# Reordering the paired batch pipeline over the SP, ACT and DVE queues, with the residual add moved into its own pair, and splitting the slot one-hot into two halves

A Trainium2 kernel in raw Bass, reviewed for correctness before it was run.

## The reference

~~~python
import numpy as np
import jax
import jax.numpy as jnp
def _softmax(x, axis=-1):
    return jax.nn.softmax(x, axis=axis)
def _gelu(x):
    return jax.nn.gelu(x, approximate=True)
def _silu(x):
    return jax.nn.silu(x)
def _sigmoid(x):
    return jax.nn.sigmoid(x)
def _layernorm(x, axis=-1, eps=1e-05):
    m = jnp.mean(x, axis=axis, keepdims=True)
    v = jnp.var(x, axis=axis, keepdims=True)
    return (x - m) / jnp.sqrt(v + eps)
def _scatter_add(tgt, idx, src, axis=0):
    return tgt.at[idx].add(src)
def _segment_sum(src, seg, n):
    return jax.ops.segment_sum(src, seg, n)
kernel_name = 'mk_prb_d1_jaxref_r4_eb16c9'
def setup_inputs(seed: int=0):
    np.random.seed(seed)
    _w = jnp.asarray
    def _L0_attn_setup():
        import jax, jax.numpy as jnp
        import numpy as np
        D_MODEL = 256
        STATE_DIM = 64
        BATCH = 4
        SEQ_LEN = 1024
        key = jax.random.key(seed)
        k_u, k_B, k_C = jax.random.split(key, 3)
        u = jax.random.normal(k_u, (BATCH, SEQ_LEN, D_MODEL), dtype=jnp.float32)
        log_lambda = jnp.linspace(2.94, 4.6, STATE_DIM, dtype=jnp.float32)
        B_w = jax.random.normal(k_B, (STATE_DIM, D_MODEL), dtype=jnp.float32) / np.sqrt(D_MODEL)
        C_w = jax.random.normal(k_C, (D_MODEL, STATE_DIM), dtype=jnp.float32) / np.sqrt(STATE_DIM)
        D = jnp.ones((D_MODEL,), dtype=jnp.float32)
        return {'u': u, 'log_lambda': log_lambda, 'B_w': B_w, 'C_w': C_w, 'D': D}
    _L0_attn_in = _L0_attn_setup()
    def _L0_ffn_setup():
        import jax, jax.numpy as jnp
        import numpy as np
        B, S, D, E, F = (4, 512, 256, 8, 1024)
        MIN_CAPACITY = 4
        def _make_waff():
            g = D // E
            scale = E / D
            w = np.zeros((E, D), np.float32)
            for i in range(E):
                w[i, i * g:(i + 1) * g] = scale
            return jnp.asarray(w)
        key = jax.random.key(seed)
        ks = jax.random.split(key, 6)
        inputs = jax.random.normal(ks[0], (B, S, D), dtype=jnp.float32)
        W1 = jax.random.normal(ks[1], (E, D, F), dtype=jnp.float32) * (1.0 / np.sqrt(D))
        b1 = jnp.zeros((E, F), dtype=jnp.float32)
        W2 = jax.random.normal(ks[2], (E, F, D), dtype=jnp.float32) * (1.0 / np.sqrt(F))
        b2 = jnp.zeros((E, D), dtype=jnp.float32)
        return {'inputs': inputs, 'waff': _make_waff(), 'W1': W1, 'b1': b1, 'W2': W2, 'b2': b2, 'affinity_threshold': jnp.float32(0.5)}
    _L0_ffn_in = _L0_ffn_setup()
    _d = {'L0_attn_u': _L0_attn_in['u'], 'L0_attn_log_lambda': _L0_attn_in['log_lambda'], 'L0_attn_B_w': _L0_attn_in['B_w'], 'L0_attn_C_w': _L0_attn_in['C_w'], 'L0_attn_D': _L0_attn_in['D'], 'L0_ffn_waff': _L0_ffn_in['waff'], 'L0_ffn_W1': _L0_ffn_in['W1'], 'L0_ffn_b1': _L0_ffn_in['b1'], 'L0_ffn_W2': _L0_ffn_in['W2'], 'L0_ffn_b2': _L0_ffn_in['b2'], 'L0_ffn_affinity_threshold': _L0_ffn_in['affinity_threshold']}
    _x0 = _d['L0_attn_u']
    _d['L0_attn_u'] = jax.random.normal(jax.random.fold_in(jax.random.key(seed), 1), (16, 512, 256), dtype=_x0.dtype)
    del _x0
    return _d
def reference(L0_attn_u, L0_attn_log_lambda, L0_attn_B_w, L0_attn_C_w, L0_attn_D, L0_ffn_waff, L0_ffn_W1, L0_ffn_b1, L0_ffn_W2, L0_ffn_b2, L0_ffn_affinity_threshold):
    def _L0_attn_ref(u, log_lambda, B_w, C_w, D):
        import jax, jax.numpy as jnp
        import numpy as np
        D_MODEL = 256
        STATE_DIM = 64
        BATCH = 4
        SEQ_LEN = 1024
        batch, seq_len, d = u.shape
        Bu = jnp.einsum('bld,nd->bln', u, B_w)
        lam = jax.nn.sigmoid(log_lambda)
        t = jnp.arange(seq_len, dtype=lam.dtype)
        kernel = lam[None, :] ** t[:, None]
        fft_len = 1
        while fft_len < 2 * seq_len:
            fft_len *= 2
        K_hat = jnp.fft.rfft(kernel, n=fft_len, axis=0)
        Bu_hat = jnp.fft.rfft(Bu, n=fft_len, axis=1)
        h_hat = K_hat[None, :, :] * Bu_hat
        h = jnp.fft.irfft(h_hat, n=fft_len, axis=1)[:, :seq_len, :]
        y = jnp.einsum('bln,dn->bld', h, C_w) + D * u
        return y
    def _L0_ffn_ref(inputs, waff, W1, b1, W2, b2, affinity_threshold):
        import jax, jax.numpy as jnp
        import numpy as np
        B, S, D, E, F = (4, 512, 256, 8, 1024)
        MIN_CAPACITY = 4
        def _make_waff():
            g = D // E
            scale = E / D
            w = np.zeros((E, D), np.float32)
            for i in range(E):
                w[i, i * g:(i + 1) * g] = scale
            return jnp.asarray(w)
        num = jnp.einsum('bsd,ed->bse', inputs, waff)
        x_norm = jnp.linalg.norm(inputs, axis=-1, keepdims=True)
        w_norm = jnp.linalg.norm(waff, axis=-1)
        aff = num / (x_norm * w_norm[None, None, :] + 1e-09)
        router_probs = jax.nn.softmax(aff, axis=-1)
        cap = jnp.floor(S * jax.nn.sigmoid(aff.mean() - affinity_threshold)).astype(jnp.int32)
        cap = jnp.minimum(jnp.maximum(cap, MIN_CAPACITY), S)
        tcr = jax.nn.one_hot(jnp.argmax(router_probs, axis=-1), E, dtype=inputs.dtype)
        order = jnp.argsort(-aff, axis=1)
        ranks = jnp.argsort(order, axis=1)
        ecr = (ranks < cap).astype(inputs.dtype)
        dispatch = tcr * ecr
        masks = jnp.moveaxis(dispatch, -1, 0)
        def body(acc, expert):
            W1e, b1e, W2e, b2e, me = expert
            xi = inputs * me[..., None]
            h = jax.nn.gelu(xi @ W1e + b1e, approximate=False)
            return (acc + (h @ W2e + b2e), None)
        out, _ = jax.lax.scan(body, jnp.zeros_like(inputs), (W1, b1, W2, b2, masks))
        return out
    x = L0_attn_u
    xn = _layernorm(x, axis=-1)
    x = x + _L0_attn_ref(xn, L0_attn_log_lambda, L0_attn_B_w, L0_attn_C_w, L0_attn_D) + _L0_ffn_ref(xn, L0_ffn_waff, L0_ffn_W1, L0_ffn_b1, L0_ffn_W2, L0_ffn_b2, L0_ffn_affinity_threshold)
    return x
_drawn_inputs = setup_inputs
def setup_inputs(seed=0):
    import zlib
    import numpy as np
    out = dict(_drawn_inputs(seed))
    spreads = {'L0_attn_D': (1.0, 0.2), 'L0_ffn_b1': (0.0, 0.302), 'L0_ffn_b2': (0.0, 0.1)}
    factors = {}
    for name, (base, spread) in spreads.items():
        noise = np.random.default_rng([zlib.crc32(name.encode()), seed]).standard_normal(out[name].shape)
        drawn = base * np.exp(spread * noise) if base else spread * noise
        out[name] = jnp.asarray(drawn.astype(out[name].dtype))
    for name, factor in factors.items():
        out[name] = (out[name] * factor).astype(out[name].dtype)
    return out
~~~

## The kernel before

This version passed the check below.

Parts that the change does not touch are left out, as marked.

~~~python
import concourse.bass as bass
from concourse import mybir
from contextlib import ExitStack
F32 = mybir.dt.float32
F16 = mybir.dt.float16
I32 = mybir.dt.int32
ACT = mybir.ActivationFunctionType
ALU = mybir.AluOpType
AX = mybir.AxisListType
RMAX = bass.bass_isa.ReduceOp.max
P = 128
def moe_ssm_kernel(nc, u, log_lambda, B_w, C_w, D_w, waff, W1, b1, W2, b2, threshold, out, xn_dram, base_dram, num_dram):
    B, S, D = u.shape
    N = B_w.shape[0]
    E, _, F = W1.shape
    Q = S // P
    T = B * Q
    TOKENS = B * S
    K = D // P
    C = F // P
    W = 2 * P
    NT = TOKENS // W + E - 1
    NS = 2 * NT
    PAIRS = B // 2
    UW = K * F
    assert N == 64 and B * E == P and K * F == C * D
    EPS = 1e-5
    XS = 2.0 ** 11
    NEAR = -(2.0 ** -25)
# ... lines 30 to 36 left out
    with ExitStack() as ctx:
        def sb(name, cols, dt=F32, rows=P):
            return ctx.enter_context(nc.sbuf_tensor(name, [rows, cols], dt))
        def sem(name):
            return ctx.enter_context(nc.semaphore(name))
# ... lines 42 to 51 left out
        NE = N + E
# ... lines 53 to 88 left out
        QD = Q * D
# ... lines 90 to 109 left out
        TE = T * E
# ... lines 111 to 126 left out
        HW = C * W
# ... lines 128 to 138 left out
        def psum(name, cols):
            return ctx.enter_context(nc.psum_tensor(name, [P, cols], F32))
# ... lines 141 to 152 left out
        CQ = C // 4
        QW = CQ * W
# ... lines 155 to 177 left out
        PARAMS = 10 * 16
        PEEL = 4
        assert NT % 2 == 1
        @block.sync
        def _(sp):
            def load(dst, src):
                sp.dma_start(dst, src).then_inc(s["params_in"], 16)
            load(st_b, B_w)
            load(st_c[:, :, 0, :], C_w.rearrange("(k p) n -> p k n", p=P))
# ... lines 187 to 189 left out
            load(st_b2, b2)
            load(lam[0:N, 0:1], log_lambda)
            load(lam[N:2 * N, 0:1], log_lambda)
            load(d_bc[:, :], D_w.partition_broadcast(P))
            load(thr_bc[:, :], threshold.partition_broadcast(P))
            for n in range(2, 4):
                sp.dma_start(xb[n], u_q[n]).then_inc(x_in[n], 16)
            def number(v, top):
                return v if isinstance(v, int) else sp.snap(v, min_val=0, max_val=top)
            def rows_out(bat, n, pair):
                b = number(bat, B - 1)
                done = bat + 1 if isinstance(bat, int) else sp.snap(bat + 1)
                sp.wait_ge(s["xn_ok"], done)
                sp.dma_start(xn_q[bass.ds(b, 1)].rearrange("a p q d -> (a p) q d"), xnb[n % 2]).then_inc(xn_out[n % 2], 16)
            def base_rows_out(bat, n):
                b = number(bat, B - 1)
                done = bat + 1 if isinstance(bat, int) else sp.snap(bat + 1)
                sp.wait_ge(s["base_ok"], done)
                sp.dma_start(base_q[bass.ds(b, 1)].rearrange("a p q d -> (a p) q d"), xb[n]).then_inc(base_out[n], 16)
            def rows_in(bat, n, left):
                b = number(bat, B - 1)
                left = left if isinstance(left, int) else sp.snap(left)
                sp.wait_ge(base_out[n], left)
                sp.dma_start(xb[n], u_q[bass.ds(b, 1)].rearrange("a p q d -> (a p) q d")).then_inc(x_in[n], 16)
            def num_out(bat, h):
                b = number(bat, B - 1)
                done = bat + 1 if isinstance(bat, int) else sp.snap(bat + 1)
                sp.wait_ge(s["num_ok"], done)
                sp.dma_start(num_q[bass.ds(b, 1)].rearrange("a e s -> (a e) s"), hs[h][N:NE, :]).then_inc(s[f"num_out{h}"], 16)
            def weights_in(e, w, cut_before):
                e_, n = number(e, E - 1), cut_before[1]
                done = cut_before[0] if isinstance(cut_before[0], int) else sp.snap(cut_before[0])
                sp.wait_ge(s["wlo_ok"], done)
                src = (w1_v if w == 0 else w2_v)[bass.ds(e_, 1)].rearrange("a p k f -> (a p) k f")
                sp.dma_start(raw[n].rearrange("p (k f) -> p k f", k=K if w == 0 else C), src).then_inc(w_in[n], 16)
            def turn(i, first=False, last=False):
                for pr in range(2):
                    for h in range(2):
                        rows_out(i * 4 + (2 * pr + h), 2 * pr + h, None)
                    m = 2 - 2 * pr
                    if not (first and pr == 0):
                        for h in range(2):
                            base_rows_out(i * 4 + (2 * pr - 2 + h), m + h)
                        if not (last and pr == 1):
                            for h in range(2):
                                rows_in(i * 4 + (2 * pr + 2 + h), m + h, i * 16 + 16 * pr)
                    for h in range(2):
                        num_out(i * 4 + (2 * pr + h), h)
                    if not last:
                        for w in range(2):
                            weights_in(i * 2 + (pr + 2), w, (i * 4 + (2 * pr + w + 1), 2 * pr + w))
            turn(0, first=True)
            with sp.Fori(1, PAIRS // 2 - 1) as i:
                turn(i)
            turn(PAIRS // 2 - 1, last=True)
            for h in range(2):
                sp.wait_ge(s[f"num_out{h}"], 16 * (B // 2))
            sp.wait_ge(s["bu_ok"], B)
            sp.dma_start(num_rows, num_dram).then_inc(s["num_back"], 16)
            for h in range(2):
                base_rows_out(B - 2 + h, 2 + h)
        @block.gpsimd
        def _(pool):
            g = nc.gpsimd
            link_n = [0]
            def link(ins):
                link_n[0] += 1
                ins.then_inc(s["r_pool"], 1)
                pool.wait_ge(s["r_pool"], link_n[0])
            link(g.memset(ident[:], 1.0))
            link(g.affine_select(out=ident[:], in_=ident[:], compare_op=ALU.is_equal, fill=0.0, base=0,
                                 pattern=[[-1, P]], channel_multiplier=1))
            link(g.memset(ones[:], 1.0))
            link(g.iota(iota_i[:], [[1, P]], base=0, channel_multiplier=0))
            link(g.tensor_copy(iota_f[:], iota_i[:]))
            link(g.iota(iota_i[:, 0:1], [[0, 1]], base=1, channel_multiplier=1))
            g.tensor_copy(pcol[:, 0:1], iota_i[:, 0:1]).then_inc(s["consts"], 1)
            pool.wait_ge(s["consts"], 1)
            def gate(before):
                wait(pool, s["gates"], before)
                g.tensor_tensor(cnt[:, 5:6], ones[:, 0:1], ones[:, 0:1], ALU.add).then_inc(s["gates"], 1)
            def weight_bound(uu, n):
                pool.wait_ge(s["wsum_ok"], uu + 1)
                gate(uu)
                g.partition_all_reduce(wmax[:, n:n + 1], wsum[:, n:n + 1], P, RMAX).then_inc(s["wmax_ok"], 1)
            def turn(i, last=False):
                for pr in range(2):
                    for h in range(2):
                        n = 2 * pr + h
                        bat = i * 4 + n
                        pool.wait_ge(s["xn_ok"], bat + 1)
                        wait(pool, s["dx_ok"], bat * 2)
                        g.tensor_tensor(dxn, xnb[h], d_bc[:].rearrange("p (a d) -> p a d", a=1).to_broadcast([P, Q, D]),
                                        ALU.mult).then_inc(s["dx_ok"], 1)
                        pool.wait_ge(s["dx_ok"], i * 8 + (2 * n + 1))
                        g.tensor_tensor(xb[n], xb[n], dxn, ALU.add).then_inc(s["dx_ok"], 1)
                    if not (last and pr == 1):
                        for w in range(2):
                            weight_bound(i * 4 + (2 * pr + 2 + w), 2 - 2 * pr + w)
            pool.wait_ge(s["params_in"], PARAMS)
            pool.wait_ge(s["pe_const"], 4)
            pool.wait_ge(s["b1_max"], 1)
            g.partition_all_reduce(small[:, 56:64], small[:, 48:56], P, RMAX).then_inc(s["b1_bound"], 1)
            for w in range(2):
                weight_bound(w, w)
            turn(0)
            with pool.Fori(1, PAIRS // 2 - 1) as i:
                turn(i)
            turn(PAIRS // 2 - 1, last=True)
            gx, gb, sc = [s["gx0"], s["gx1"]], [s["gb0"], s["gb1"]], [s["sc0"], s["sc1"]]
            for n in range(2):
                pool.wait_ge(xn_out[n], 16 * (B // 2))
            for n in range(4):
                pool.wait_ge(base_out[n], 16 * (B // 4))
            link(g.tensor_copy(ones16, ones[:]))
            link(g.iota(iota_i[:, 0:T], [[1, Q], [Q, B]], base=0, channel_multiplier=0))
            link(g.tensor_copy(tnum, iota_i[:, 0:T]))
            g.affine_select(out=tri16, in_=ones16, compare_op=ALU.is_gt, fill=0.0, base=0,
                            pattern=[[1, P]], channel_multiplier=-1).then_inc(s["tri_ok"], 1)
            pool.wait_ge(s["e_ok"], 1)
            for quarter in range(4):
                ts = slice(quarter * T // 4, (quarter + 1) * T // 4)
                g.tensor_tensor(v16[:, 1, ts, :], e16[:, ts, :],
                                tnum[:, ts].rearrange("p (t a) -> p t a", a=1).to_broadcast([P, T // 4, NS]),
                                ALU.mult).then_inc(s["tile_no_ok"], 1)
            pool.wait_ge(s["idx_ok"], 1)
            for p in range(2):
                g.memset(xg[p], 0.0).then_inc(s["cleared"], 1)
            pool.wait_ge(s["cleared"], 2)
            bound = pool.to_reg(TOKENS - 1)
            def is_tile(j):
                return not isinstance(j, int) or 0 <= j < NT
            def step(m, r, gate_no):
                t_out, t_base = m - 5, m - 3
                if is_tile(m):
                    wait(pool, s["f_xt"], m - 1)
                    gate(gate_no)
                    g.tensor_copy(idx_x[:, 2 * r:2 * r + 2], idx_all[:, bass.ds(m * 2, 2)]).then_inc(s["ix"], 1)
                    pool.wait_ge(s["ix"], m + 1)
                    gate(gate_no + 1)
                    gate_no = gate_no + 2
                    for h in range(2):
                        g.indirect_dma_start(out=xg[r % 2][:, h * D:(h + 1) * D], out_offset=None, in_=xn_dram,
                                             in_offset=bass.IndirectOffsetOnAxis(
                                                 ap=idx_x[:, 2 * r + h:2 * r + h + 1], axis=0),
                                             bounds_check=bound, oob_is_err=False).then_inc(gx[r % 2], 16)
                rb = (r + 1) % 4
                if is_tile(t_out):
                    pool.wait_ge(s["f_o"], t_out + 1)
                    gate(gate_no)
                    gate_no = gate_no + 1
                if isinstance(m, int) and m == 3:
                    pool.wait_ge(s["mtok_ok"], 1)
                    g.tensor_tensor(e16, e16, mtok.rearrange("p (t a) -> p t a", a=1).to_broadcast([P, T, NS]),
                                    ALU.mult).then_inc(s["kept_e_ok"], 1)
                    pool.wait_ge(s["mask_ok"], 1)
                    for p in range(2):
                        g.memset(bg[p], 0.0).then_inc(s["cleared"], 1)
                    pool.wait_ge(s["cleared"], 4)
                if is_tile(t_base):
                    g.tensor_copy(idx_b[:, 2 * rb:2 * rb + 2], idx_all[:, bass.ds(t_base * 2, 2)]).then_inc(s["ib"], 1)
                if is_tile(t_out):
                    ro = (r + 3) % 4
                    for h in range(2):
                        g.indirect_dma_start(out=out_rows,
                                             out_offset=bass.IndirectOffsetOnAxis(
                                                 ap=idx_b[:, 2 * ro + h:2 * ro + h + 1], axis=0),
                                             in_=og[ro % 2][:, h * D:(h + 1) * D], in_offset=None,
                                             bounds_check=bound, oob_is_err=False).then_inc(sc[ro % 2], 16)
                if is_tile(t_base):
                    pool.wait_ge(s["ib"], t_base + 1)
                    gate(gate_no)
                    gate_no = gate_no + 1
                    for h in range(2):
                        g.indirect_dma_start(out=bg[rb % 2][:, h * D:(h + 1) * D], out_offset=None, in_=base_dram,
                                             in_offset=bass.IndirectOffsetOnAxis(
                                                 ap=idx_b[:, 2 * rb + h:2 * rb + h + 1], axis=0),
                                             bounds_check=bound, oob_is_err=False).then_inc(gb[rb % 2], 16)
                return gate_no
            gates = B
# ... lines 370 to 377 left out
            for p in range(2):
                pool.wait_ge(sc[p], 32 * ((NT + 1 - p) // 2))
        @block.scalar
        def _(act):
# ... lines 382 to 394 left out
            def deviation(pair, pr):
                act.wait_ge(s["stats"], pair + 1)
                a.activation(rstd[pr], ve[pr], ACT.Sqrt).then_inc(s["std"], 1)
            def high_parts(pair, pr):
                act.wait_ge(s["wscale_ok"], pair + 1)
                for w in range(2):
                    uu = pair * 2 + w
                    a.activation(whi[:, bass.ds(uu * UW, UW)], raw[2 * pr + w], ACT.Copy,
                                 scale=scale_w[:, bass.ds(uu, 1)]).then_inc(s["whi_ok"], 1)
            def weight_sums(pair, pr, loads):
                for w in range(2):
                    n = 2 * pr + w
# ... lines 407 to 409 left out
            def turn(i, first=False, last=False):
                for pr in range(2):
                    pair = i * 2 + pr
                    if not (first and pr == 0):
                        high_parts(pair, pr)
                    for h in range(2):
                        for k in range(K):
                            m = (2 * pr + h) * K + k
                            act.wait_ge(s["xt_ok"], i * (4 * K) + (m + 1))
                            if not (first and pr == 0):
                                act.wait_ge(s["bu_ok"], i * 4 + (2 * pr + h - 1))
                            a.copy(xnt[h][:, k, :], ps_t[:, k * S:(k + 1) * S]).then_inc(s["xt_out"], 1)
                    for h in range(2):
                        act.wait_ge(s["bu_ok"], i * 4 + (2 * pr + h + 1))
                        if not (first and pr == 0):
                            act.wait_ge(s[f"num_out{h}"], i * 32 + 16 * pr)
                        a.copy(hs[h][N:NE, :], bu_bank[h][N:NE, :]).then_inc(s["num_ok"], 1)
                    if first and pr == 0:
                        high_parts(pair, pr)
                    if not (last and pr == 1):
                        weight_sums(pair + 1, 1 - pr, i * 16 + 16 * (1 + pr))
                        deviation(pair + 1, 1 - pr)
            deviation(0, 0)
            weight_sums(0, 0, 16)
            turn(0, first=True)
            with act.Fori(1, PAIRS // 2 - 1) as i:
                turn(i)
            turn(PAIRS // 2 - 1, last=True)
            act.wait_ge(s["xnorm_ok"], 1)
            a.activation(sq0, xnorm, ACT.Sqrt).then_inc(s["xroot_ok"], 1)
# ... lines 440 to 476 left out
            act.wait_ge(s["idx_ok"], 1)
            def step(j, p):
                split_x(j + 1, 1 - p)
                hidden(j)
# ... lines 481 to 488 left out
        def _(pe):
# ... lines 490 to 500 left out
            t.transpose(ps_g[:, 64:64 + E * C], st_b1, ident[0:E * C, 0:E * C]).then_inc(s["pe_const"], 1)
            t.matmul(ps_g[:, 128:128 + D], ones[0:E, :], st_b2, start=True, stop=True).then_inc(s["pe_const"], 1)
            pe.wait_ge(s["dve_const"], 1)
            for k in range(K):
                last = t.matmul(ps_g[:, 0:E], ones[:], watsq[:, k * E:(k + 1) * E], start=(k == 0), stop=(k == K - 1))
            last.then_inc(s["pe_const"], 1)
            def turn(i):
                for pr in range(2):
                    pair = i * 2 + pr
                    for h in range(2):
                        bat = i * 4 + (2 * pr + h)
                        pe.wait_ge(s["xn_ok"], bat + 1)
                        for k in range(K):
                            if not (isinstance(i, int) and i == 0 and pr == 0 and h == 0):
                                pe.wait_ge(s["xt_out"], bat * K + (k + 1 - K))
                            for q in range(Q):
                                last = t.transpose(ps_t[:, k * S + q * P:k * S + (q + 1) * P],
                                                   xnb[h][:, q, k * P:(k + 1) * P], ident[:])
                            last.then_inc(s["xt_ok"], 1)
                    for h in range(2):
                        bat = i * 4 + (2 * pr + h)
                        pe.wait_ge(s["xt_out"], bat * K + K)
                        if not (isinstance(i, int) and i == 0 and pr == 0):
                            pe.wait_ge(s["scan_ok"], bat - 1)
                            pe.wait_ge(s["num_ok"], bat - 1)
                        for k in range(K):
                            last = t.matmul(bu_bank[h][0:NE, :], bwk[:, k, :], xnt[h][:, k, :],
                                            start=(k == 0), stop=(k == K - 1))
                        last.then_inc(s["bu_ok"], 1)
                    for h in range(2):
                        bat = i * 4 + (2 * pr + h)
                        if not (isinstance(i, int) and i == 0 and pr == 0):
                            pe.wait_ge(s["base_ok"], bat - 1)
                        pe.wait_ge(s["scan_ok"], bat + 1)
                        for q in range(Q):
                            last = t.matmul(y_bank(h, q), hs[h][0:N, q * P:(q + 1) * P], ct[0:N, :],
# ... lines 537 to 540 left out
            with pe.Fori(1, PAIRS // 2) as i:
                turn(i)
            pe.wait_ge(s["num_back"], 16)
            pe.wait_ge(s["scan_ok"], B)
            pe.wait_ge(s["num_ok"], B)
# ... lines 546 to 560 left out
            for q in range(Q):
                t.transpose(ps_t[:, q * P:(q + 1) * P], aff[:, q * P:(q + 1) * P], ident[:])
            t.matmul(ps_t[:, S:S + 1], ones[:], small[:, 16:17], start=True, stop=True).then_inc(s["aff_t"], 1)
            pe.wait_ge(s["gb_ok"], 1)
            pe.wait_ge(s["base_ok"], B)
# ... lines 566 to 568 left out
            t.matmul(ps_s[:, 0:TE], tri16, oh16, start=True, stop=True)
            t.matmul(ps_bu[:, 0:TE], ones16, oh16, start=True, stop=True).then_inc(s["counts_ok"], 1)
            for e in range(1, E):
                masked(e)
# ... lines 573 to 634 left out
            pe.wait_ge(s["g_out"], E)
            def step(j, p, k):
                rows_t(j + 1, 1 - p, k + p)
                up(j, p)
# ... lines 639 to 654 left out
        def _(dve):
# ... lines 656 to 661 left out
            def power_of_two(dst, src, n, exps):
# ... lines 663 to 665 left out
                link(v.tensor_scalar(dst.bitcast(I32), exps, 23, None, ALU.logical_shift_left))
            def stats_of(pair, nb, first):
                pr = nb // 2
                for h in range(2):
                    n = nb + h
                    if isinstance(pair, int):
                        dve.wait_ge(x_in[n], 16 * (pair // 2 + 1))
                    else:
                        dve.wait_ge(x_in[n], first)
                    for q in range(Q):
                        c = (h * Q + q) * 6
                        last = v.bn_stats(stats[:, c:c + 6], xb[n][:, q, :])
                last.then_inc(s["r_dve2"], 1)
                dve.wait_ge(s["r_dve2"], pair * 2 + 1)
                v.memset(cnt[:, 4:5], 0.0)
                for c in range(2 * Q):
                    last = v.bn_aggr(mv[pr][:, 2 * c:2 * c + 2], stats[:, c * 6:(c + 1) * 6])
                last.then_inc(s["r_dve2"], 1)
                dve.wait_ge(s["r_dve2"], pair * 2 + 2)
                v.tensor_scalar(ve[pr], mv[pr].rearrange("p (t m) -> p t m", m=2)[:, :, 1],
                                EPS, None, ALU.add).then_inc(s["stats"], 1)
            def rstd_of(pair, pr):
                r_ = rstd[pr]
                v_ = ve[pr]
                nw = s["newton"]
                dve.wait_ge(s["std"], pair + 1)
                v.reciprocal(r_, r_).then_inc(nw, 1)
                dve.wait_ge(nw, pair * 5 + 1)
                v.tensor_tensor(newt[:, :], r_, r_, ALU.mult).then_inc(nw, 1)
                dve.wait_ge(nw, pair * 5 + 2)
                v.tensor_tensor(newt[:, :], newt[:, :], v_, ALU.mult).then_inc(nw, 1)
                dve.wait_ge(nw, pair * 5 + 3)
                v.tensor_scalar(newt[:, :], newt[:, :], -0.5, 1.5, ALU.mult, ALU.add).then_inc(nw, 1)
                dve.wait_ge(nw, pair * 5 + 4)
                v.tensor_tensor(r_, r_, newt[:, :], ALU.mult).then_inc(nw, 1)
                dve.wait_ge(nw, pair * 5 + 5)
                v.tensor_tensor(newt[:, :], mv[pr].rearrange("p (t m) -> p t m", m=2)[:, :, 1], r_,
                                ALU.mult).then_inc(s["ratio_c"], 1)
                dve.wait_ge(s["ratio_c"], pair + 1)
                v.tensor_tensor(ratio_all[:, bass.ds(pair * (2 * Q), 2 * Q)], newt[:, :], r_, ALU.mult)
            def weight_scales(pair, pr):
                ws = s["wchain"]
                dve.wait_ge(s["wmax_ok"], pair * 2 + 2)
                ex = exp_w[:, bass.ds(pair * 2, 2)]
                v.tensor_scalar(ex, wmax[:, 2 * pr:2 * pr + 2].bitcast(I32), 23, None,
                                ALU.logical_shift_right).then_inc(ws, 1)
                dve.wait_ge(ws, pair * 3 + 1)
                v.tensor_scalar(ex, ex, -1.0, 268.0, ALU.mult, ALU.add).then_inc(ws, 1)
                dve.wait_ge(ws, pair * 3 + 2)
                v.tensor_scalar(ex, ex, 250.0, 4.0, ALU.min, ALU.max).then_inc(ws, 1)
                dve.wait_ge(ws, pair * 3 + 3)
                v.tensor_scalar(scale_w[:, bass.ds(pair * 2, 2)].bitcast(I32), ex, 23, None,
                                ALU.logical_shift_left).then_inc(s["wscale_ok"], 1)
            def low_part(pair, pr, w):
                uu = pair * 2 + w
                dve.wait_ge(s["whi_ok"], uu + 1)
                v.scalar_tensor_tensor(out=wlo[:, bass.ds(uu * UW, UW)], in0=raw[2 * pr + w],
                                       scalar=scale_w[:, bass.ds(uu, 1)], in1=whi[:, bass.ds(uu * UW, UW)],
                                       op0=ALU.mult, op1=ALU.subtract).then_inc(s["wlo_ok"], 1)
            def add_y(bat, n):
                dve.wait_ge(s["y_ok"], bat + 1)
                dve.wait_ge(s["dx_ok"], bat * 2 + 2)
                xf = xb[n].rearrange("p q d -> p (q d)")
                if n % 2 == 0:
                    v.tensor_tensor(xf, ps_y[:, :], xf, ALU.add).then_inc(s["base_ok"], 1)
                else:
                    v.tensor_tensor(xf[:, 0:2 * D], ps_s[:, 0:2 * D], xf[:, 0:2 * D], ALU.add)
                    v.tensor_tensor(xf[:, 2 * D:4 * D], ps_g[:, 0:2 * D], xf[:, 2 * D:4 * D],
                                    ALU.add).then_inc(s["base_ok"], 1)
            def turn(i, first=False, last=False):
                for pr in range(2):
                    pair = i * 2 + pr
                    for h in range(2):
                        n = 2 * pr + h
                        bat = i * 4 + n
                        if not (first and pr == 0):
                            dve.wait_ge(s["xt_ok"], (bat - 1) * K)
                            dve.wait_ge(s["dx_ok"], (bat - 2) * 2 + 1)
                            dve.wait_ge(xn_out[h], pair * 16)
                        for q in range(Q):
                            tt = h * Q + q
                            ins = v.tensor_scalar(xnb[h][:, q, :], xb[n][:, q, :], mv[pr][:, 2 * tt:2 * tt + 1],
                                                  rstd[pr][:, tt:tt + 1], ALU.subtract, ALU.mult)
                        ins.then_inc(s["xn_ok"], 1)
                    if not (first and pr == 0):
                        for h in range(2):
                            add_y(i * 4 + (2 * pr - 2 + h), 2 - 2 * pr + h)
                    if first and pr == 0:
                        weight_scales(0, 0)
                    else:
                        low_part(pair, pr, 0)
                    for h in range(2):
                        dve.wait_ge(s["bu_ok"], i * 4 + (2 * pr + h + 1))
                        v.tensor_tensor_scan(hs[h][0:N, :], lam_c[0:N, :].to_broadcast([N, S]), bu_bank[h][0:N, :], 0.0,
                                             ALU.mult, ALU.add).then_inc(s["scan_ok"], 1)
                    if first and pr == 0:
                        low_part(pair, pr, 0)
                    low_part(pair, pr, 1)
                    if not (last and pr == 1):
                        stats_of(pair + 1, 2 * (1 - pr), i * 16 + 16 * (1 + pr))
                        weight_scales(pair + 1, 1 - pr)
                        rstd_of(pair + 1, 1 - pr)
            stats_of(0, 0, None)
            dve.wait_ge(s["pe_const"], 2)
            v.tensor_copy(bwk[:, :, 0:N], ps_s[:, 0:K * N].rearrange("p (k n) -> p k n", k=K))
            v.tensor_copy(ct[:, :], ps_s[:, 128:128 + D])
            link(v.tensor_copy(bwk[:, :, N:NE], ps_s[:, 384:384 + K * E].rearrange("p (k n) -> p k n", k=K)))
            v.tensor_tensor(watsq.rearrange("p (k n) -> p k n", k=K), bwk[:, :, N:NE], bwk[:, :, N:NE], ALU.mult).then_inc(s["dve_const"], 1)
            dve.wait_ge(s["pe_const"], 5)
            dve.wait_ge(s["act_const"], 1)
            link(v.tensor_scalar(lam[:, 2:3], lam[:, 1:2], 1.0, None, ALU.add))
# ... lines 777 to 779 left out
            v.tensor_copy(c_bc[:, :], ps_g[:, 128:128 + D])
            link(v.tensor_scalar(small[:, 8:16], small[:, 0:8], 1e-30, None, ALU.max))
            link(v.reciprocal(small[:, 24:32], small[:, 8:16]))
            link(v.tensor_tensor(small[:, 32:40], small[:, 24:32], ps_g[:, 0:E], ALU.mult))
            link(v.tensor_tensor(small[:, 8:16], small[:, 0:8], small[:, 32:40], ALU.add))
            link(v.tensor_scalar(wnorm[:, :], small[:, 8:16], 0.5, None, ALU.mult))
            v.memset(cnt[:, 0:1], 0.0).then_inc(s["dve_const"], 1)
            dve.wait_ge(s["dve_const"], 2)
            v.tensor_reduce(small[:, 48:56], b1t[:, :].rearrange("p (e c) -> p e c", c=C), AX.X, ALU.max,
                            apply_absolute_value=True).then_inc(s["b1_max"], 1)
            rstd_of(0, 0)
            turn(0, first=True)
            with dve.Fori(1, PAIRS // 2 - 1) as i:
                turn(i)
            turn(PAIRS // 2 - 1, last=True)
            for h in range(2):
                add_y(B - 2 + h, 2 + h)
            for n in range(2):
                dve.wait_ge(base_out[n], 16 * (B // 4))
            def te(x):
                return x.rearrange("p (t e) -> p t e", e=E)
            def bt_(x):
                return x.rearrange("p (t a) -> p t a", a=1).to_broadcast([P, T, E])
            def be_(x):
                return x.rearrange("p (a e) -> p a e", a=1).to_broadcast([P, T, E])
            v.tensor_copy(xnorm.rearrange("p (q b) -> p q b", q=Q),
                          ratio_all[:, :].rearrange("p (b q) -> p q b", q=Q)).then_inc(s["xnorm_ok"], 1)
            dve.wait_ge(s["xroot_ok"], 1)
            link(v.tensor_scalar(sq1, sq0, 1e-30, None, ALU.max))
            link(v.reciprocal(ratio, sq1))
            link(v.tensor_tensor(sq1, ratio, xnorm, ALU.mult))
# ... lines 811 to 875 left out
            link(v.tensor_reduce(best, te(rden), AX.X, ALU.max))
            v.tensor_tensor(te(oh16), be_(small[:, 40:48]), bt_(best), ALU.is_equal).then_inc(s["oh_ok"], 1)
            dve.wait_ge(s["counts_ok"], 1)
            link(v.tensor_copy(cnt_e.rearrange("p (e t) -> p t e", e=E), te(ps_bu[:, 0:TE])))
# ... lines 880 to 894 left out
            link(v.tensor_tensor(scan_e.rearrange("p (e t) -> p e t", e=E), scan_e.rearrange("p (e t) -> p e t", e=E),
                                 adj.rearrange("p (e a) -> p e a", a=1).to_broadcast([P, E, T]), ALU.add))
            link(v.tensor_tensor(te(pos4), te(ps_s[:, 0:TE]), scan_e.rearrange("p (e t) -> p t e", e=E), ALU.add))
            link(v.tensor_tensor(pos4, pos4, oh16, ALU.mult))
            link(v.tensor_reduce(pos, te(pos4), AX.X, ALU.add))
            link(v.tensor_copy(pos_i, pos))
            v.tensor_scalar(hi_i, pos_i, 7, None, ALU.logical_shift_right)
            link(v.tensor_scalar(lo_i, pos_i, P - 1, None, ALU.bitwise_and))
            v.tensor_copy(hi_f, hi_i)
            link(v.tensor_copy(lo_f, lo_i))
            v.tensor_tensor(e16, iota_f[:, 0:NS].rearrange("p (a j) -> p a j", a=1).to_broadcast([P, T, NS]),
                            hi_f.rearrange("p (t a) -> p t a", a=1).to_broadcast([P, T, NS]),
                            ALU.is_equal).then_inc(s["e_ok"], 1)
            def place(quarter):
                ts = slice(quarter * T // 4, (quarter + 1) * T // 4)
                v.tensor_tensor(lo16[:, ts, :], iota_f[:, :].rearrange("p (a l) -> p a l", a=1).to_broadcast([P, T // 4, P]),
                                lo_f[:, ts].rearrange("p (t a) -> p t a", a=1).to_broadcast([P, T // 4, P]),
                                ALU.is_equal).then_inc(s["planes_ok"], 1)
            dve.wait_ge(s["hi_found"], 1)
            v.tensor_scalar(search[:, 4:5], search[:, 0:1], -1.0, None, ALU.mult)
            link(v.tensor_scalar(key_hi, key_hi, search[:, 0:1], 2.0 ** 17, ALU.add, ALU.mult))
            v.memset(search[:, 0:1], -(2.0 ** 15 - 0.5))
            v.tensor_tensor(key_hi, key_hi, low_half, ALU.add).then_inc(s["key_lo_ok"], 1)
            dve.wait_ge(s["e_ok"], 1)
            link(v.tensor_scalar(v16[:, 0], e16, pcol[:, 0:1], None, ALU.mult))
            for quarter in range(4):
                place(quarter)
            tc = tcmp.rearrange("p (j e) -> p j e", e=E)
            link(v.tensor_tensor(tc, iota_f[:, 0:NT].rearrange("p (j a) -> p j a", a=1).to_broadcast([P, NT, E]),
                                 t_incl.rearrange("p (a e) -> p a e", a=1).to_broadcast([P, NT, E]), ALU.is_ge))
            te_f = mask_slot[:, 0:NT]
            link(v.tensor_reduce(te_f, tc, AX.X, ALU.add))
            link(v.tensor_scalar(te_f, te_f, float(E - 1), None, ALU.min))
            link(v.tensor_copy(tile_expert, te_f))
            dve.wait_ge(s["inverse_ok"], 1)
            iv = mask_slot
            link(v.tensor_scalar(iv, ps_s[:, 0:NS], 0.5, float(4 * TOKENS), ALU.is_lt, ALU.mult))
            link(v.tensor_tensor(iv, ps_s[:, 0:NS], iv, ALU.add))
            link(v.scalar_tensor_tensor(out=iv, in0=ps_s[:, NS:2 * NS], scalar=float(P), in1=iv, op0=ALU.mult, op1=ALU.add))
# ... lines 934 to 961 left out
            def kept_by_slot():
                dve.wait_ge(s["kept_inv"], 1)
                v.tensor_copy(mask_slot, ps_num[:, 0:NS]).then_inc(s["mask_ok"], 1)
            def masked_sum():
                for e in range(E):
# ... lines 967 to 986 left out
            def result(j, p, k):
# ... lines 988 to 1004 left out
                v.tensor_tensor(og[p].rearrange("p (h d) -> p h d", h=2), yr[p].rearrange("p (h d) -> p h d", h=2),
                                c_bc[:, :].rearrange("p (a d) -> p a d", a=1).to_broadcast([P, 2, D]),
                                ALU.add).then_inc(s["f_o"], 1)
            def step(j, p, k):
                x_low(j + 1, 1 - p)
                if isinstance(j, int) and j == 0:
# ... lines 1011 to 1028 left out
_INS = ["L0_attn_u", "L0_attn_log_lambda", "L0_attn_B_w", "L0_attn_C_w", "L0_attn_D", "L0_ffn_waff",
        "L0_ffn_W1", "L0_ffn_b1", "L0_ffn_W2", "L0_ffn_b2", "L0_ffn_affinity_threshold"]
def kernel(**inputs):
# ... lines 1032 to 1036 left out
    for name in _INS:
# ... lines 1038 to 1041 left out
        args.append(nc.dram_tensor(name, a.shape, F32, kind="ExternalInput").ap())
    shape = inputs["L0_attn_u"].shape
    out = nc.dram_tensor("out", shape, F32, kind="ExternalOutput").ap()
    rows = [shape[0] * shape[1], shape[2]]
    xn = nc.dram_tensor("xn_rows", rows, F32).ap()
    base = nc.dram_tensor("base_rows", rows, F32).ap()
    num = nc.dram_tensor("router_rows", [shape[0] * inputs["L0_ffn_waff"].shape[0], shape[1]], F32).ap()
# ... lines 1049 to 1052 left out
~~~

## The change

The change shortens the per-pair critical path of the attention phase. Each pair's `add_y`, base-row store and refill of `xb` now happen in the same pair rather than one pair later. The weight loads, weight sums and low parts start earlier, and the weight-scale chain is interleaved with the Newton steps of `rstd_of` so that their waits overlap. In the routing phase the one-hot `e16` is built in two halves, so that GpSimd can start on the first half while VectorE serves the threshold search.

~~~diff
--- before.py
+++ after.py
@@ -195,9 +195,9 @@
             for n in range(2, 4):
                 sp.dma_start(xb[n], u_q[n]).then_inc(x_in[n], 16)
             def number(v, top):
                 return v if isinstance(v, int) else sp.snap(v, min_val=0, max_val=top)
-            def rows_out(bat, n, pair):
+            def rows_out(bat, n):
                 b = number(bat, B - 1)
                 done = bat + 1 if isinstance(bat, int) else sp.snap(bat + 1)
                 sp.wait_ge(s["xn_ok"], done)
                 sp.dma_start(xn_q[bass.ds(b, 1)].rearrange("a p q d -> (a p) q d"), xnb[n % 2]).then_inc(xn_out[n % 2], 16)
@@ -221,34 +221,31 @@
                 done = cut_before[0] if isinstance(cut_before[0], int) else sp.snap(cut_before[0])
                 sp.wait_ge(s["wlo_ok"], done)
                 src = (w1_v if w == 0 else w2_v)[bass.ds(e_, 1)].rearrange("a p k f -> (a p) k f")
                 sp.dma_start(raw[n].rearrange("p (k f) -> p k f", k=K if w == 0 else C), src).then_inc(w_in[n], 16)
-            def turn(i, first=False, last=False):
+            def turn(i, last=False):
                 for pr in range(2):
                     for h in range(2):
-                        rows_out(i * 4 + (2 * pr + h), 2 * pr + h, None)
-                    m = 2 - 2 * pr
-                    if not (first and pr == 0):
-                        for h in range(2):
-                            base_rows_out(i * 4 + (2 * pr - 2 + h), m + h)
-                        if not (last and pr == 1):
-                            for h in range(2):
-                                rows_in(i * 4 + (2 * pr + 2 + h), m + h, i * 16 + 16 * pr)
-                    for h in range(2):
-                        num_out(i * 4 + (2 * pr + h), h)
+                        rows_out(i * 4 + (2 * pr + h), 2 * pr + h)
                     if not last:
                         for w in range(2):
                             weights_in(i * 2 + (pr + 2), w, (i * 4 + (2 * pr + w + 1), 2 * pr + w))
-            turn(0, first=True)
+                    for h in range(2):
+                        num_out(i * 4 + (2 * pr + h), h)
+                    if last and pr == 1:
+                        for h in range(2):
+                            sp.wait_ge(s[f"num_out{h}"], 16 * (B // 2))
+                        sp.wait_ge(s["bu_ok"], B)
+                        sp.dma_start(num_rows, num_dram).then_inc(s["num_back"], 16)
+                    for h in range(2):
+                        base_rows_out(i * 4 + (2 * pr + h), 2 * pr + h)
+                    if not last:
+                        for h in range(2):
+                            rows_in(i * 4 + (2 * pr + 4 + h), 2 * pr + h, i * 16 + 16)
+            turn(0)
             with sp.Fori(1, PAIRS // 2 - 1) as i:
                 turn(i)
             turn(PAIRS // 2 - 1, last=True)
-            for h in range(2):
-                sp.wait_ge(s[f"num_out{h}"], 16 * (B // 2))
-            sp.wait_ge(s["bu_ok"], B)
-            sp.dma_start(num_rows, num_dram).then_inc(s["num_back"], 16)
-            for h in range(2):
-                base_rows_out(B - 2 + h, 2 + h)
         @block.gpsimd
         def _(pool):
             g = nc.gpsimd
             link_n = [0]
@@ -305,10 +302,10 @@
             link(g.iota(iota_i[:, 0:T], [[1, Q], [Q, B]], base=0, channel_multiplier=0))
             link(g.tensor_copy(tnum, iota_i[:, 0:T]))
             g.affine_select(out=tri16, in_=ones16, compare_op=ALU.is_gt, fill=0.0, base=0,
                             pattern=[[1, P]], channel_multiplier=-1).then_inc(s["tri_ok"], 1)
-            pool.wait_ge(s["e_ok"], 1)
             for quarter in range(4):
+                pool.wait_ge(s["e_ok"], 1 + quarter // 2)
                 ts = slice(quarter * T // 4, (quarter + 1) * T // 4)
                 g.tensor_tensor(v16[:, 1, ts, :], e16[:, ts, :],
                                 tnum[:, ts].rearrange("p (t a) -> p t a", a=1).to_broadcast([P, T // 4, NS]),
                                 ALU.mult).then_inc(s["tile_no_ok"], 1)
@@ -418,17 +415,18 @@
                             act.wait_ge(s["xt_ok"], i * (4 * K) + (m + 1))
                             if not (first and pr == 0):
                                 act.wait_ge(s["bu_ok"], i * 4 + (2 * pr + h - 1))
                             a.copy(xnt[h][:, k, :], ps_t[:, k * S:(k + 1) * S]).then_inc(s["xt_out"], 1)
+                    if first and pr == 0:
+                        high_parts(pair, pr)
+                    if not (last and pr == 1):
+                        weight_sums(pair + 1, 1 - pr, i * 16 + 16 * (1 + pr))
                     for h in range(2):
                         act.wait_ge(s["bu_ok"], i * 4 + (2 * pr + h + 1))
                         if not (first and pr == 0):
                             act.wait_ge(s[f"num_out{h}"], i * 32 + 16 * pr)
                         a.copy(hs[h][N:NE, :], bu_bank[h][N:NE, :]).then_inc(s["num_ok"], 1)
-                    if first and pr == 0:
-                        high_parts(pair, pr)
                     if not (last and pr == 1):
-                        weight_sums(pair + 1, 1 - pr, i * 16 + 16 * (1 + pr))
                         deviation(pair + 1, 1 - pr)
             deviation(0, 0)
             weight_sums(0, 0, 16)
             turn(0, first=True)
@@ -683,40 +681,52 @@
                 last.then_inc(s["r_dve2"], 1)
                 dve.wait_ge(s["r_dve2"], pair * 2 + 2)
                 v.tensor_scalar(ve[pr], mv[pr].rearrange("p (t m) -> p t m", m=2)[:, :, 1],
                                 EPS, None, ALU.add).then_inc(s["stats"], 1)
-            def rstd_of(pair, pr):
+            def rstd_of(pair, pr, between=lambda n: None):
                 r_ = rstd[pr]
                 v_ = ve[pr]
                 nw = s["newton"]
                 dve.wait_ge(s["std"], pair + 1)
                 v.reciprocal(r_, r_).then_inc(nw, 1)
+                between(0)
                 dve.wait_ge(nw, pair * 5 + 1)
                 v.tensor_tensor(newt[:, :], r_, r_, ALU.mult).then_inc(nw, 1)
+                between(1)
                 dve.wait_ge(nw, pair * 5 + 2)
                 v.tensor_tensor(newt[:, :], newt[:, :], v_, ALU.mult).then_inc(nw, 1)
+                between(2)
                 dve.wait_ge(nw, pair * 5 + 3)
                 v.tensor_scalar(newt[:, :], newt[:, :], -0.5, 1.5, ALU.mult, ALU.add).then_inc(nw, 1)
+                between(3)
                 dve.wait_ge(nw, pair * 5 + 4)
                 v.tensor_tensor(r_, r_, newt[:, :], ALU.mult).then_inc(nw, 1)
                 dve.wait_ge(nw, pair * 5 + 5)
                 v.tensor_tensor(newt[:, :], mv[pr].rearrange("p (t m) -> p t m", m=2)[:, :, 1], r_,
                                 ALU.mult).then_inc(s["ratio_c"], 1)
                 dve.wait_ge(s["ratio_c"], pair + 1)
                 v.tensor_tensor(ratio_all[:, bass.ds(pair * (2 * Q), 2 * Q)], newt[:, :], r_, ALU.mult)
-            def weight_scales(pair, pr):
+            def weight_scales(pair, pr, steps=False):
                 ws = s["wchain"]
-                dve.wait_ge(s["wmax_ok"], pair * 2 + 2)
                 ex = exp_w[:, bass.ds(pair * 2, 2)]
-                v.tensor_scalar(ex, wmax[:, 2 * pr:2 * pr + 2].bitcast(I32), 23, None,
-                                ALU.logical_shift_right).then_inc(ws, 1)
-                dve.wait_ge(ws, pair * 3 + 1)
-                v.tensor_scalar(ex, ex, -1.0, 268.0, ALU.mult, ALU.add).then_inc(ws, 1)
-                dve.wait_ge(ws, pair * 3 + 2)
-                v.tensor_scalar(ex, ex, 250.0, 4.0, ALU.min, ALU.max).then_inc(ws, 1)
-                dve.wait_ge(ws, pair * 3 + 3)
-                v.tensor_scalar(scale_w[:, bass.ds(pair * 2, 2)].bitcast(I32), ex, 23, None,
-                                ALU.logical_shift_left).then_inc(s["wscale_ok"], 1)
+                def step(n):
+                    if n == 0:
+                        dve.wait_ge(s["wmax_ok"], pair * 2 + 2)
+                        v.tensor_scalar(ex, wmax[:, 2 * pr:2 * pr + 2].bitcast(I32), 23, None,
+                                        ALU.logical_shift_right).then_inc(ws, 1)
+                        return
+                    dve.wait_ge(ws, pair * 3 + n)
+                    if n == 1:
+                        v.tensor_scalar(ex, ex, -1.0, 268.0, ALU.mult, ALU.add).then_inc(ws, 1)
+                    elif n == 2:
+                        v.tensor_scalar(ex, ex, 250.0, 4.0, ALU.min, ALU.max).then_inc(ws, 1)
+                    else:
+                        v.tensor_scalar(scale_w[:, bass.ds(pair * 2, 2)].bitcast(I32), ex, 23, None,
+                                        ALU.logical_shift_left).then_inc(s["wscale_ok"], 1)
+                if steps:
+                    return step
+                for n in range(4):
+                    step(n)
             def low_part(pair, pr, w):
                 uu = pair * 2 + w
                 dve.wait_ge(s["whi_ok"], uu + 1)
                 v.scalar_tensor_tensor(out=wlo[:, bass.ds(uu * UW, UW)], in0=raw[2 * pr + w],
@@ -747,25 +757,27 @@
                             ins = v.tensor_scalar(xnb[h][:, q, :], xb[n][:, q, :], mv[pr][:, 2 * tt:2 * tt + 1],
                                                   rstd[pr][:, tt:tt + 1], ALU.subtract, ALU.mult)
                         ins.then_inc(s["xn_ok"], 1)
                     if not (first and pr == 0):
-                        for h in range(2):
-                            add_y(i * 4 + (2 * pr - 2 + h), 2 - 2 * pr + h)
-                    if first and pr == 0:
-                        weight_scales(0, 0)
-                    else:
                         low_part(pair, pr, 0)
+                        if not (last and pr == 1):
+                            low_part(pair, pr, 1)
                     for h in range(2):
                         dve.wait_ge(s["bu_ok"], i * 4 + (2 * pr + h + 1))
                         v.tensor_tensor_scan(hs[h][0:N, :], lam_c[0:N, :].to_broadcast([N, S]), bu_bank[h][0:N, :], 0.0,
                                              ALU.mult, ALU.add).then_inc(s["scan_ok"], 1)
                     if first and pr == 0:
-                        low_part(pair, pr, 0)
-                    low_part(pair, pr, 1)
+                        weight_scales(0, 0)
+                        low_part(0, 0, 0)
+                        low_part(0, 0, 1)
+                    if last and pr == 1:
+                        low_part(pair, pr, 1)
+                    else:
+                        stats_of(pair + 1, 2 * (1 - pr), i * 16 + 16 * (1 + pr))
+                    for h in range(2):
+                        add_y(i * 4 + (2 * pr + h), 2 * pr + h)
                     if not (last and pr == 1):
-                        stats_of(pair + 1, 2 * (1 - pr), i * 16 + 16 * (1 + pr))
-                        weight_scales(pair + 1, 1 - pr)
-                        rstd_of(pair + 1, 1 - pr)
+                        rstd_of(pair + 1, 1 - pr, weight_scales(pair + 1, 1 - pr, steps=True))
             stats_of(0, 0, None)
             dve.wait_ge(s["pe_const"], 2)
             v.tensor_copy(bwk[:, :, 0:N], ps_s[:, 0:K * N].rearrange("p (k n) -> p k n", k=K))
             v.tensor_copy(ct[:, :], ps_s[:, 128:128 + D])
@@ -791,10 +803,8 @@
             turn(0, first=True)
             with dve.Fori(1, PAIRS // 2 - 1) as i:
                 turn(i)
             turn(PAIRS // 2 - 1, last=True)
-            for h in range(2):
-                add_y(B - 2 + h, 2 + h)
             for n in range(2):
                 dve.wait_ge(base_out[n], 16 * (B // 4))
             def te(x):
                 return x.rearrange("p (t e) -> p t e", e=E)
@@ -901,22 +911,26 @@
             v.tensor_scalar(hi_i, pos_i, 7, None, ALU.logical_shift_right)
             link(v.tensor_scalar(lo_i, pos_i, P - 1, None, ALU.bitwise_and))
             v.tensor_copy(hi_f, hi_i)
             link(v.tensor_copy(lo_f, lo_i))
-            v.tensor_tensor(e16, iota_f[:, 0:NS].rearrange("p (a j) -> p a j", a=1).to_broadcast([P, T, NS]),
-                            hi_f.rearrange("p (t a) -> p t a", a=1).to_broadcast([P, T, NS]),
-                            ALU.is_equal).then_inc(s["e_ok"], 1)
+            def half_tile(half):
+                ts = slice(half * T // 2, (half + 1) * T // 2)
+                v.tensor_tensor(e16[:, ts, :], iota_f[:, 0:NS].rearrange("p (a j) -> p a j", a=1).to_broadcast([P, T // 2, NS]),
+                                hi_f[:, ts].rearrange("p (t a) -> p t a", a=1).to_broadcast([P, T // 2, NS]),
+                                ALU.is_equal).then_inc(s["e_ok"], 1)
             def place(quarter):
                 ts = slice(quarter * T // 4, (quarter + 1) * T // 4)
                 v.tensor_tensor(lo16[:, ts, :], iota_f[:, :].rearrange("p (a l) -> p a l", a=1).to_broadcast([P, T // 4, P]),
                                 lo_f[:, ts].rearrange("p (t a) -> p t a", a=1).to_broadcast([P, T // 4, P]),
                                 ALU.is_equal).then_inc(s["planes_ok"], 1)
+            half_tile(0)
             dve.wait_ge(s["hi_found"], 1)
             v.tensor_scalar(search[:, 4:5], search[:, 0:1], -1.0, None, ALU.mult)
             link(v.tensor_scalar(key_hi, key_hi, search[:, 0:1], 2.0 ** 17, ALU.add, ALU.mult))
             v.memset(search[:, 0:1], -(2.0 ** 15 - 0.5))
             v.tensor_tensor(key_hi, key_hi, low_half, ALU.add).then_inc(s["key_lo_ok"], 1)
-            dve.wait_ge(s["e_ok"], 1)
+            half_tile(1)
+            dve.wait_ge(s["e_ok"], 2)
             link(v.tensor_scalar(v16[:, 0], e16, pcol[:, 0:1], None, ALU.mult))
             for quarter in range(4):
                 place(quarter)
             tc = tcmp.rearrange("p (j e) -> p j e", e=E)
~~~

## The check

The check is the build for the chip, then a run in the instruction-level simulator with its race detector on. The run must end, and the outputs must be finite and agree with the reference within bounds. The ways it can end:

A. it passes
B. a data race: two accesses to the same memory (SBUF, PSUM or DRAM) that nothing orders, a PSUM bank conflict among them
C. a semaphore race: a wait that different increments can meet, or an increment or clear that is not ordered with a wait and can change what the wait sees
D. deadlock or hang: instructions wait on each other for ever, whether the build finds the cycle, the simulator stops, or the run times out
E. NaN or inf turns up in an output or on the way
F. wrong values: finite, but they differ from the reference by more than the check allows
G. a read of memory that was never written or still holds another tile's data, or an access out of bounds
H. the build refuses the kernel: no space, an operand or instruction that the hardware rules do not allow, or a check of the builder such as low-precision accumulation
I. the chip stops the program with an error

## The review, before the run

Sizes: B=16, Q=4, K=2, T=64, NS=78, PAIRS=8. The turns are i=0, a loop over i=1..2, and i=3. Pair p means 2i+pr.

**Deadlock, the highest risk, since three queues were reordered.**
- SP in pair p waits in turn for xn(p), wlo(p), num(p), base(p) and `base_out`(p).
- DVE does xn(p), low(p), scan(p), stats(p+1), add_y(p), rstd(p+1). stats(p+1) needs the `rows_in` that SP issues in pair p-1, and that needs base(p-1). DVE has already passed that point.
- ACT now runs `weight_sums(p+1)` before the num copy. It needs `w_in` for expert p+1, which SP loads in pair p-1 after wlo(p-1).
- `rstd_of(p+1)` needs wmax(p+1). Pool produces it after dx(p), from that `weight_sums`.
- In the first pair, `high_parts` waits for `wscale_ok`, which now follows the scans. The scans need only bu(0) and bu(1), hence the `xt_out` increments that ACT makes before `high_parts`. No cycle.

**Counts.**
- `rows_in(i * 4 + (2 * pr + 4 + h), 2 * pr + h, i * 16 + 16)` loads batches 4..15. The largest index is 8+2+4+1=15.
- `x_in[n]` therefore reaches 16(i+2) during turn i. `stats_of` asks 16(i+1) for n=2,3 and 16(i+2) for n=0,1, which matches.
- `base_out[n]` gets 4×16=64, the value the final waits ask.
- Each pair makes two `wlo_ok` increments in unit order, including the split last pair. `weights_in` asks i*4+2pr+w+1, exactly that unit.
- `wchain` gets three increments per pair and `newton` five. `between(0..3)` runs all four steps, and step n from 1 on waits for `pair * 3 + n`.
- `num_out{h}` reaches 8×16=128.

**Buffers used again.**
- `xb[n]`: Pool's add waits for `xn_ok`, `add_y` waits for `dx_ok >= bat*2+2`, the store waits for `base_ok`, and the reload waits for `base_out[n]`. Closed.
- `hs[h][0:N]`: scan(bat+2) must follow PE's y(bat). `add_y(bat)` waits for `y_ok` and comes earlier in DVE order than that scan.
- `hs[h][N:NE]`: the ACT copy still waits for the previous pair's `num_out`.
- `raw[n]`: overwritten only after its low part, which waited for `whi_ok`; both ACT reads precede that.
- `wsum` and `wmax` columns: reused two pairs later, behind `wscale_ok` and `high_parts`.
- `mv`, `ve`, `rstd`: `stats_of` now stands before `add_y` in a pair, but the other parity's readers are earlier in DVE order, ahead of the `r_dve2` waits and the `stats` increment in `stats_of`. ACT's read of `ve` is closed by `std`.

**PSUM.** PE still waits for `base_ok >= bat-1` before rewriting a y bank, and for `scan_ok` and `num_ok` before `bu_bank`. ACT and DVE share `bu_bank` on partitions 64..71 and 0..63. These are separate quadrants, which the Trainium skill's PSUM page allows at the same time. `stats_of` touches no PSUM.

**`num_back`.** The DMA into `num_rows` follows the same facts as before: `xn_ok` 16, `base_ok` 14, `num_ok` 16, both `num_out`, `bu_ok` 16. DVE's order also makes `xn_ok` 16 imply all of pair 6.

**Slot one-hot.** `half_tile(0)` raises `e_ok` to 1 and `half_tile(1)` raises it to 2. Pool asks `1 + quarter // 2`, so quarters 0,1 read t<32 and quarters 2,3 read t>=32. DVE's own full read of `e16` waits for 2. Pool's `v16[:, 1]` and DVE's `v16[:, 0]` are disjoint. The second half now waits behind `hi_found`. The PE inverse also needs `planes_ok`, which already came after `hi_found`, so no new cycle is visible.

**Build and numerics.** The slices follow forms already used for `lo_f[:, ts]` and `e16[:, ts, :]`. Arithmetic and operands are unchanged. The `rows_out` callers match its new signature, and SP takes as many snapped values per turn as before.

**Least trusted place.** `hi_f[:, 32:64]` now lives past the first `e_ok`, while Pool writes `v16` and the low-key search runs. Its address is in omitted lines, so aliasing would be a race. Its sibling `lo_f` is read later still by `place`, which makes that unlikely. The omitted output of `weight_sums` is the second unknown. Its `pair` argument suggests a per-unit slice that nobody else yet uses.

Chances: A 0.86, B 0.06, C 0.01, D 0.03, E 0.005, F 0.01, G 0.01, H 0.01, I 0.005.

Forecast: A

## The result

The version passed the check.

## Which parts matter

Each of these was run through the same check:

- the change without its part at lines 905 to 918 (from `v.tensor_tensor(e16, iota_f[:, 0:NS].rearrange("p (a j) -> p a j", a=1`) of the kernel before: deadlocked ("DeadlockException: Deadlock detected! / simulate(): machine quiescent with 53 timeline(s) still parked — deadlock: /   core 0 I-1347: parked on SemWait { wait: SyncWait { sync_type: semaphore, id: 163, ant_name: Some("idx_ok"), wait_mode: sem_ge_imm, wait_value: Some(1), wait_reg: None }, receive_overhead_ns: 4 }")

## Why

The parts that had to agree on counts or queue order do agree, and the run with its race detector on confirmed it. Only one reduced version was run. It bears on the split one-hot; the rest below is read from the code.

**Split one-hot.** `half_tile(0)` and `half_tile(1)` each end in `.then_inc(s["e_ok"], 1)`, so `e_ok` reaches 2. GpSimd waits with `pool.wait_ge(s["e_ok"], 1 + quarter // 2)`: 1 for quarters 0 and 1 (t below 32), 2 for quarters 2 and 3. VectorE waits for 2 before it reads all of `e16` into `v16[:, 0]`.

In the reduced version VectorE again builds `e16` with one instruction and one increment, while GpSimd still asks for 2. That wait comes after the only increment in data order and before GpSimd's own `pool.wait_ge(s["idx_ok"], 1)`, and no second increment exists. The tool names one parked wait, on `idx_ok`. That is downstream of the missing increment, since index building follows `dve.wait_ge(s["inverse_ok"], 1)`. The link from GpSimd's `tile_no_ok` to `inverse_ok` is in omitted lines, so this last step is inferred.

**First pair.** `weight_scales(0, 0)` now follows the scans on VectorE, and the scans wait for `bu_ok`. On ScalarE the copies that raise `xt_out` come first and `high_parts` after them. PE therefore gets its `xt_out`, the scans run, and `wscale_ok` arrives. If `high_parts` stood ahead of those copies in the first pair, as it does in later pairs, ScalarE would wait for VectorE, VectorE for PE, and PE for ScalarE's later copies. Not run.

**Refill of `xb`.** The base store and the refill of one slot are now in the same pair, and the threshold moved with them: `rows_in(i * 4 + (2 * pr + 4 + h), 2 * pr + h, i * 16 + 16)`. Turn i's store is the (i+1)th on `base_out[n]`. With the old `i * 16 + 16 * pr`, the pr=0 slots would be asked for one store too few. Not run.

**Residual add.** `add_y` waits for `y_ok` and for `dx_ok` at `bat * 2 + 2`, so both PE's result and GpSimd's add are in. It precedes the next pair's scan on VectorE, so PE has finished reading `hs[h][0:N]` before it is rewritten. `stats_of(pair + 1, ...)` now runs before `add_y`, but reads the other two `xb` slots.

**Weights.** ScalarE runs `weight_sums(pair + 1, ...)` before the copy that raises `num_ok`. SP issues the weights of pair 2 and later in the pair before the one in which ScalarE sums them, ahead of that pair's `num_out`. For these weights SP does not sit on `num_ok` with the needed load still unissued. The loads for pairs 0 and 1 are in omitted lines.

**Interleaved chains.** `between(0)` to `between(3)` issue all four weight-scale steps. `wchain` gains three per pair, and step n from 1 on waits for `pair * 3 + n`. The Newton steps keep their own semaphore. Leaving out one `between` call would lose a step and starve `wscale_ok` or a later wait. Not run.

**Not settled.** No other part was taken out and run. The addresses of `hi_f`, `v16` and the search buffers, and the producer of `hi_found`, are in omitted lines. For these the evidence is the pass itself: no race was reported around the longer life of `hi_f`, and no cycle through `hi_found`.

## On a chip

The simulator pass does not show how DMA completions interleave on a chip; the Trainium skill's DMA page warns that two DMAs in flight on one semaphore can satisfy a wait too early. The printed code keeps a separate `base_out[n]`, `x_in[n]` and `num_out{h}` per slot and waits between uses, which is the form that page asks for, but no chip run is shown.

## The review in hindsight

The forecast was right. The step that the reduced run bears out was counting both ends of `e_ok`: "`half_tile(0)` raises `e_ok` to 1 and `half_tile(1)` raises it to 2", against GpSimd's `1 + quarter // 2`. The run with that part left out deadlocked, as that count implies. The trace of the first pair, where the scans need `xt_out` before `high_parts`, was another necessary step, which no reduced run tests.

One step was weaker than it sounded. "The PE inverse also needs `planes_ok`" was stated as fact, although the waits of that PE code are omitted. The new dependency was that GpSimd's quarters 2 and 3 now follow `hi_found`, whose producer is also omitted. "No new cycle is visible" was the fair wording, and the pass closed the question. The doubt over the address of `hi_f` was marked as resting on omitted lines and came to nothing.

## What to carry to other kernels

When one signalled instruction is split into several, recount the semaphore at both ends: check the number of increments against every wait value, and which of the pieces each value covers. Here the producer put back to one increment, with the consumer still asking for two, deadlocked the kernel. The parked wait that the tool names may be on a different semaphore, so work back to the first wait whose count cannot be reached.
